# A change to a kernel

A Trainium2 kernel in raw Bass. Each change is traced through the code before it is run; then its result is given, and at the end why.

## The inputs

The reference program's inputs, by name, type and shape:

~~~text
x: float32 [8, 128, 128]
cond_512: float32 [8, 64]
L0_cond_W_dec: float32 [64, 3870]
L0_cond_b_dec: float32 [3870]
L0_cond_V: float32 [30, 128]
L0_ffn_q_w: float32 [128, 128]
L0_ffn_q_b: float32 [128]
L0_ffn_k_w: float32 [128, 64]
L0_ffn_k_b: float32 [64]
L0_ffn_v_w: float32 [128, 64]
L0_ffn_v_b: float32 [64]
L0_ffn_o_w: float32 [128, 128]
L0_ffn_o_b: float32 [128]
L0_ffn_router_w: float32 [128, 8]
L0_ffn_router_b: float32 [8]
L0_ffn_w1: float32 [8, 128, 256]
L0_ffn_b1: float32 [8, 256]
L0_ffn_w2: float32 [8, 256, 128]
L0_ffn_b2: float32 [8, 128]
L1_cond_k_aff_w: float32 [128, 64]
L1_cond_k_aff_b: float32 [128]
L1_cond_k_w: float32 [128, 128]
L1_cond_k_b: float32 [128]
L1_cond_o_aff_w: float32 [128, 64]
L1_cond_o_aff_b: float32 [128]
L1_cond_o_w: float32 [128, 128]
L1_cond_o_b: float32 [128]
L1_ffn_router_w: float32 [8, 128]
L1_ffn_w1: float32 [8, 128, 512]
L1_ffn_w2: float32 [8, 512, 128]
~~~

## The kernel

This version passes the check below. Parts that the changes do not touch are left out, as marked.

~~~python
from contextlib import ExitStack
import concourse.bass as bass
from concourse import mybir
BATCH, SEQ, D = 8, 128, 128
TOK = BATCH * SEQ
HALF = 512
HALVES = TOK // HALF
PER_HALF = HALF // SEQ
COND = 64
RANK = 30
HEADS, KPH = 16, 4
GROUPS = HEADS // 4
E = 8
CHUNKS = (256 // 128, 512 // 128)
H1, D1 = 16, D // 16
NEAR = H1 // 2 + 1
MOE_SCALE = 0.3
DEMOD_EPS = 1e-8
TOP_EPS = 1e-8
F32 = mybir.dt.float32
FR = mybir.dt.float32r
F16 = mybir.dt.float16
ALU = mybir.AluOpType
ACT = mybir.ActivationFunctionType
AX = mybir.AxisListType
def columns(*fields):
    at, found = 0, {}
    for name, width in fields:
        found[name] = (at, at + width)
        at += width
    return found, at
ROWS = 32
COND_AT, COND_W = columns(("cond", ROWS), ("ubias", 128), ("kaff", D), ("oaff", D), ("wdec", ROWS * D))
QKV = 3 * HEADS * KPH
PROJ_AT, PROJ_W = columns(("vt", 128), ("w", QKV), ("bias", QKV), ("one", 1), ("mq", 1), ("mk", 1), ("vrep", 128), ("ident", 128))
CONST_AT, CONST_W = columns(
    ("ident", 128), ("wk", D), ("wk_t", D), ("wo_t", D), ("kb", D), ("ow", D), ("rw0", E), ("rw1", E),
    ("rb", BATCH * E), ("rank", BATCH * E), ("b1", E * CHUNKS[0]), ("ob0", 1), ("ob1", 1))
JOBS = [(layer, e, half) for layer in range(2) for e in range(E) for half in range(HALVES)]
CHUNK_LIST = [(j, fc) for j, (layer, _, _) in enumerate(JOBS) for fc in range(CHUNKS[layer])]
FIRST_CHUNK = {j: c for c, (j, fc) in enumerate(CHUNK_LIST) if fc == 0}
END_CHUNK = {j: c + 1 for c, (j, fc) in enumerate(CHUNK_LIST)}
JOBS_PER_LAYER = E * HALVES
WARM_UP = 14
B2_AFTER = (0, 1)
LAG = 2
def program(nc, cond_pack, proj_pack, x_t, const_pack, sel_pack, w_layer0, w_layer1, out):
    with ExitStack() as ctx:
        def sb(name, shape, dt=F32):
            return ctx.enter_context(nc.sbuf_tensor(name, shape, dt))
        def sem(name):
            return ctx.enter_context(nc.semaphore(name))
        bank = [ctx.enter_context(nc.psum_tensor(f"bank{i}", [128, 512], F32)) for i in range(8)]
        early = sb("early", [128, COND_W])
        condp = early[0:COND + 1, :]
        ao = early[:, 0:TOK]
        projp = sb("projp", [128, PROJ_W])
        g = sb("g", [128, 3, 512])
# ... lines 59 to 63 left out
        def C(name):
            a, b = CONST_AT[name]
            return const[:, a:b]
        def PP(name):
            a, b = PROJ_AT[name]
            return projp[:, a:b]
        def CP(name):
            a, b = COND_AT[name]
            return condp[:, a:b]
        ones_at = sb("ones_at", [128, GROUPS, 32])
        zeros = sb("zeros", [128, 512], F16)
        eps = sb("eps", [128, 1])
        ident16 = sb("ident16", [128, 128], F16)
# ... lines 77 to 90 left out
        negm = sb("negm", [128, 2, GROUPS, 128], F16)
        rz = sb("rz", [128, SEQ])
        newton = sb("newton", [128, SEQ])
        xhs = sb("xhs", [128, TOK])
        mo = sb("mo", [128, TOK])
        mo_hi = sb("mo_hi", [128, TOK], FR)
        mo_lo = sb("mo_lo", [128, TOK], FR)
# ... lines 98 to 106 left out
        parts = sb("parts", [128, BATCH, 2 * E], FR)
        comb_t = sb("comb_t", [16, HALVES, HALF], FR)
        style = sb("style", [128, 2, BATCH])
        style2 = sb("style2", [128, 2, BATCH])
        wsq = sb("wsq", [128, 2, D])
        demod_step = sb("demod_step", [128, 2 * BATCH])
        demod = sb("demod", [128, 2, BATCH])
        wmod = sb("wmod", [128, BATCH, D])
        kx2 = val[:, 0:4, :].rearrange("p a b -> p (a b)").rearrange("p (b c) -> p b c", b=BATCH)
        gram = val[:, 4:6, :].rearrange("p t (s h) -> p t s h", s=H1)
        amat = val[:, 6:8, :].rearrange("p i (t s h) -> p i t s h", t=2, s=H1)
        dots = early[:, 0:2 * NEAR * D]
        att_t = early[:, 2 * NEAR * D:2 * NEAR * D + 2 * SEQ].rearrange("p (i c) -> p i c", i=2)
        diag = g[:, 0:2, :].rearrange("p a b -> p (a b)").rearrange("p (b c) -> p b c", b=BATCH)
        prod = probs[:, :, :, :].rearrange("p i a b -> p i (a b)")
        small = sb("small", [128, 2, 2, 2, H1])
        def view(t, first, dims):
            a = t[:, ...] if not isinstance(t, bass.AP) else t
            return bass.AP(tensor=a.tensor, offset=a.offset + first, ap=[list(a.ap[0]), *[list(x) for x in dims]])
        def u_copy(blk, n):
            return (urep[:, :, blk, :].rearrange("p b (c k) -> p b c k", c=4)[:, :, :, 4 * n:4 * n + 4],
                    view(bank[4 + n], 0, [[1, BATCH], [32, 4], [128, 4]]))
        ld_proj, ld_cond, ld_x, ld_const = sem("ld_proj"), sem("ld_cond"), sem("ld_x"), sem("ld_const")
        ld_w = [sem("ld_w_even"), sem("ld_w_odd")]
        stored = sem("stored")
        zeros_made, consts_made, sel_done = sem("zeros_made"), sem("consts_made"), sem("sel_done")
        wstack_mm, wstack_done = sem("wstack_mm"), sem("wstack_done")
        u_mm, u_rows, u_tr, u_done, u_copied = sem("u_mm"), sem("u_rows"), sem("u_tr"), sem("u_done"), sem("u_copied")
        style_mm, ubias_done, style_done = sem("style_mm"), sem("ubias_done"), sem("style_done")
        demod_mm, demod_log, demod_read, demod_done, diag_done = (
            sem("demod_mm"), sem("demod_log"), sem("demod_read"), sem("demod_done"), sem("diag_done"))
        wmod_mm, wmod_done, wsq_done, val_clear = sem("wmod_mm"), sem("wmod_done"), sem("wsq_done"), sem("val_clear")
        t_mm, t_hi, t_done = sem("t_mm"), sem("t_hi"), sem("t_done")
        proj_mm, k_hi, k_done, v_done, hs_done = sem("proj_mm"), sem("k_hi"), sem("k_done"), sem("v_done"), sem("hs_done")
        q_mm, q_hi, s1_mm, mx_done = sem("q_mm"), sem("q_hi"), sem("s1_mm"), sem("mx_done")
        negm_mm, q_done, s2_mm, exp_done = sem("negm_mm"), sem("q_done"), sem("s2_mm"), sem("exp_done")
        av_mm, log_done, inv_done, ao_done = sem("av_mm"), sem("log_done"), sem("inv_done"), sem("ao_done")
        mo_mm, mo_done, mo_split = sem("mo_mm"), sem("mo_done"), sem("mo_split")
        rt_mm, rt_sub, rt_exp, parts_done = sem("rt_mm"), sem("rt_sub"), sem("rt_exp"), sem("parts_done")
        parts_tr, comb_done, comb_two, b2_mm, acc_init = (
            sem("parts_tr"), sem("comb_done"), sem("comb_two"), sem("b2_mm"), sem("acc_init"))
        w_done, h_mm, gelu_done, hi_done, lo_done, y_mm = (
            sem("w_done"), sem("h_mm"), sem("gelu_done"), sem("hi_done"), sem("lo_done"), sem("y_mm"))
        cb_mm, cb_read, weighted_done, acc_done, x1_done = (
            sem("cb_mm"), sem("cb_read"), sem("weighted_done"), sem("acc_done"), sem("x1_done"))
        kx_dup = sem("kx_dup")
        kx_mm, kx_done, sub_done, soft_exp, a_done, prod_near, prod_far = (
            sem("kx_mm"), sem("kx_done"), sem("sub_done"), sem("soft_exp"), sem("a_done"), sem("prod_near"), sem("prod_far"))
        att_mm, att_read = sem("att_mm"), sem("att_read")
        out_done, mo_tile, mo_tile_read, acc_zero = sem("out_done"), sem("mo_tile"), sem("mo_tile_read"), sem("acc_zero")
        dve_chain, pool_chain = sem("dve_chain"), sem("pool_chain")
        block = ctx.enter_context(nc.Block())
        def weight_slot(k):
            return 512 * (k % 6) if k < E else 1024 * ((k - E + 1) % 3)
        def slot_free(k):
            if k < E:
                return k - 6 if k >= 6 else None
            return {0: 3, 1: 5, 2: 7}.get(k - E, k - 3)
        UNITS = [(kind, half, i) for half in range(HALVES)
                 for kind, n in (("k", GROUPS), ("v", half), ("hs", 1)) for i in range(n)]
        PROJ_BANKS = [3, 4, 5, 6, 7]
        def unit_free(u):
            kind = UNITS[u][0]
            n = sum(1 for x in UNITS[:u + 1] if x[0] == kind)
            return {"k": k_done, "v": v_done, "hs": hs_done}[kind], n
        @block.sync
        def _(sp):
# ... lines 174 to 178 left out
            for k in range(2 * E):
# ... lines 180 to 184 left out
                sp.dma_start(raw[:, k % 2, 0:width], w[:, e, :]).then_inc(ld_w[k % 2], 16)
            for half in range(HALVES):
                sp.wait_ge(out_done, half + 1)
                sp.dma_start(out[:, half * HALF:(half + 1) * HALF],
                             xhs[:, half * HALF:(half + 1) * HALF]).then_inc(stored, 16)
            sp.wait_ge(stored, 16 * HALVES)
        @block.tensor
        def _(pe):
            def mm(dst, lhs, rhs, start=True, stop=True, **kw):
                return nc.tensor.matmul(dst, lhs, rhs, start=start, stop=stop, **kw)
            pe.wait_ge(zeros_made, 1)
            for _ in range(WARM_UP):
                mm(bank[7][:], zeros[:, 0:128], zeros[:])
            pe.wait_ge(ld_cond, 16)
            a = COND_AT["wdec"][0]
# ... lines 200 to 223 left out
            for u, (kind, half, i) in enumerate(UNITS):
# ... lines 225 to 228 left out
                dst = bank[PROJ_BANKS[u % len(PROJ_BANKS)]]
                tokens = slice(half * HALF, (half + 1) * HALF)
                if kind == "k":
                    m = mm(dst[:], wst[:, 1, 128 * i:128 * (i + 1)], ts[:, tokens])
                elif kind == "v":
                    for b in range(BATCH):
                        m = mm(dst[:, 64 * b:64 * (b + 1)], ts[:, SEQ * b:SEQ * (b + 1)], wc[:, 128:192])
                else:
                    m = mm(dst[:], vst[:], ts[:, tokens])
                m.then_inc(proj_mm, 1)
# ... lines 239 to 243 left out
            def queries(b):
                if b >= 2:
                    pe.wait_ge(q_done, b - 1)
                for G in range(GROUPS):
                    m = mm(bank[1 + b % 2][:, 128 * G:128 * (G + 1)], wst[:, 0, 128 * G:128 * (G + 1)],
                           ts[:, SEQ * b:SEQ * (b + 1)], start=G == 0, stop=False, skip_group_check=True)
                m.then_inc(q_mm, 1)
            def first_scores(b, r):
                if b >= 1:
                    pe.wait_ge(exp_done, 4 * (b - 1) + r + 1)
                rows = slice(32 * r, 32 * r + 8)
                for G in range(GROUPS):
                    m = mm(bank[3 + r][:, 128 * G:128 * (G + 1)], hi16[rows, b % 2, 128 * G:128 * (G + 1)],
                           kop[rows, G, SEQ * b:SEQ * (b + 1)], tile_position=(32 * r, 0))
                m.then_inc(s1_mm, 1)
            queries(0)
# ... lines 260 to 264 left out
            def minus_max(b):
                pe.wait_ge(mx_done, 4 * (b + 1))
                for G in range(GROUPS):
                    m = mm(bank[1 + b % 2][:, 128 * G:128 * (G + 1)], negm[:, b % 2, G, :], ident16[:],
                           start=False, stop=G == GROUPS - 1, skip_group_check=True)
                m.then_inc(negm_mm, 1)
            def sums(b, G):
                cols = slice(128 * G, 128 * (G + 1))
                flags = dict(start=G == 0, stop=G == GROUPS - 1, skip_group_check=True)
                for r in range(4):
                    h = 4 * G + r
                    mm(bank[7][32 * r:32 * r + 32, 0:SEQ], val[:, b, 32 * h:32 * h + 32],
                       probs[:, b % 2, r, cols], tile_position=(0, 32 * r), **flags)
                for r in range(4):
                    m = mm(bank[0][32 * r:32 * r + 32, 0:SEQ], ones_at[:, G, :],
                           probs[:, b % 2, r, cols], tile_position=(0, 32 * r), **flags)
                if G == GROUPS - 1:
                    m.then_inc(av_mm, 1)
            def output_projection(half):
                pe.wait_ge(ao_done, PER_HALF * (half + 1))
                pe.wait_ge(ld_const, 32)
                mm(bank[1 + half][:], C("ow"), ao[:, half * HALF:(half + 1) * HALF]).then_inc(mo_mm, 1)
            minus_max(0)
            for b in range(BATCH):
                if b + 1 < BATCH:
                    queries(b + 1)
                pe.wait_ge(q_done, b + 1)
                for r in range(4):
                    rows = slice(32 * r, 32 * r + 32)
                    for G in range(GROUPS):
                        m = mm(bank[3 + r][:, 128 * G:128 * (G + 1)], kop[rows, G, SEQ * b:SEQ * (b + 1)],
                               qop[rows, b % 2, 128 * G:128 * (G + 1)], tile_position=(32 * r, 0))
                    m.then_inc(s2_mm, 1)
                if b + 1 < BATCH:
                    pe.wait_ge(q_hi, b + 2)
                if b + 1 < BATCH:
                    for r in range(4):
                        first_scores(b + 1, r)
                if b >= 1:
                    pe.wait_ge(ao_done, b)
                else:
                    pe.wait_ge(v_done, 1)
                    pe.wait_ge(demod_done, 1)
                pe.wait_ge(exp_done, 4 * (b + 1))
                sums(b, 0)
                sums(b, 1)
                sums(b, 2)
                if b + 1 < BATCH:
                    minus_max(b + 1)
                else:
                    output_projection(0)
                sums(b, 3)
            output_projection(1)
            def route(layer):
                for half in range(HALVES):
                    if layer == 0:
                        pe.wait_ge(mo_done, half + 1)
                    else:
                        pe.wait_ge(mo_tile_read, PER_HALF * (half + 1))
                    if layer == 0 and half == 0:
                        pe.wait_ge(ao_done, BATCH)
                    for t in range(half * PER_HALF, (half + 1) * PER_HALF):
                        m = mm(bank[0][:, E * t:E * (t + 1)], mo[:, SEQ * t:SEQ * (t + 1)], C(f"rw{layer}"))
                m.then_inc(rt_mm, 1)
                if layer == 0:
                    pe.wait_ge(diag_done, 1)
                    for b in range(BATCH):
                        m = mm(bank[5 + b // PER_HALF][:, SEQ * (b % PER_HALF):SEQ * (b % PER_HALF + 1)],
                               C("wk"), diag[:, b, :])
                    m.then_inc(wmod_mm, 1)
                pe.wait_ge(parts_done, layer + 1)
                for half in range(HALVES):
                    for t in range(PER_HALF):
                        m = nc.tensor.transpose(bank[(0, 7)[half]][0:16, 128 * t:128 * (t + 1)],
                                                parts[:, half * PER_HALF + t, :].bitcast(F32), C("ident"))
                    m.then_inc(parts_tr, 1)
            def slots(k, first, count):
                base = weight_slot(k) + 128 * first
                return slice(base, base + 128 * count)
            def first_product(c):
# ... lines 345 to 348 left out
                    if j >= 2:
                        pe.wait_ge(cb_read, j - 1)
                    mm(bank[5 + j % 2][:], sel[:, 128 * e:128 * (e + 1)], comb_t[:, half, :]).then_inc(cb_mm, 1)
                    pe.wait_ge(w_done, k + 1)
                if c >= 3:
                    pe.wait_ge(gelu_done, c - 2)
                tokens = slice(half * HALF, (half + 1) * HALF)
                at = slots(k, fc, 1)
                dst = bank[1 + c % 3][:]
                if layer == 0 and c < 2:
                    pe.wait_ge(mo_done, HALVES)
                mm(dst, w_hi[:, at], mo_hi[:, tokens], stop=False)
                mm(dst, w_hi[:, at], mo_lo[:, tokens], start=False, stop=False)
                mm(dst, w_lo[:, at], mo_hi[:, tokens], start=False).then_inc(h_mm, 1)
            def second_product(c):
                j, fc = CHUNK_LIST[c]
                layer, e, half = JOBS[j]
                k = layer * E + e
                n = CHUNKS[layer]
                if fc == 0 and j >= 2:
                    pe.wait_ge(weighted_done, j - 1)
                pe.wait_ge(lo_done, c + 1)
# ... lines 371 to 375 left out
            def experts(layer):
                first, end = FIRST_CHUNK[layer * JOBS_PER_LAYER], END_CHUNK[(layer + 1) * JOBS_PER_LAYER - 1]
                pe.wait_ge(mo_split, HALVES * (layer + 1))
                pe.wait_ge(comb_done, layer + 1)
                pe.wait_ge(comb_two, layer + 1)
                pe.wait_ge(wmod_done, 1)
                pe.wait_ge(sel_done, 1)
                for c in range(first, end + LAG):
                    if c < end:
                        first_product(c)
                    if c - LAG >= first:
                        second_product(c - LAG)
                    if layer == 0 and c in B2_AFTER:
                        half = B2_AFTER.index(c)
                        if half == 1:
                            pe.wait_ge(acc_init, 1)
                        mm(bank[0][:], selp[:, E * 128:], comb_t[:, half, :].bitcast(F32)).then_inc(b2_mm, 1)
            route(0)
            experts(0)
            for half in range(HALVES):
                pe.wait_ge(x1_done, half + 1)
                if half == 0:
                    pe.wait_ge(wmod_done, 1)
                for b in range(half * PER_HALF, (half + 1) * PER_HALF):
                    m = mm(bank[1 + half][:, SEQ * (b % PER_HALF):SEQ * (b % PER_HALF + 1)],
                           x1[:, SEQ * b:SEQ * (b + 1)], wmod[:, b, :])
                m.then_inc(kx_mm, 1)
            def output(b):
                pe.wait_ge(att_read, b + 1)
                if b >= 2:
                    pe.wait_ge(mo_tile_read, b - 1)
                mm(bank[5 + b % 2][:, 0:SEQ], C("wo_t"), att_t[:, b % 2, :]).then_inc(mo_tile, 1)
            for b in range(BATCH):
                if b >= 2:
                    pe.wait_ge(att_read, b - 1)
                pe.wait_ge(prod_near, b + 1)
                for s in range(H1):
                    if s == NEAR:
                        pe.wait_ge(prod_far, b + 1)
                    m = mm(bank[3 + b % 2][:, 0:128], prod[:, b % 2, 128 * s:128 * (s + 1)], C("ident"),
                           start=s == 0, stop=s == H1 - 1)
                m.then_inc(att_mm, 1)
                if b >= 1:
                    output(b - 1)
            output(BATCH - 1)
            route(1)
            experts(1)
        @block.scalar
        def _(act):
            def activate(dst, src, func, **kw):
                return nc.scalar.activation(dst, src, func, **kw)
            nc.scalar.preload_act_table_set("natural_log_exp_and_others")
            act.wait_ge(u_mm, 2)
            activate(urows[:, 512:1024], bank[2][:], ACT.Copy).then_inc(u_rows, 1)
            act.wait_ge(u_tr, 8)
            for blk in range(4):
                ins = activate(*u_copy(blk, 1), ACT.Copy)
            ins.then_inc(u_copied, 1)
            act.wait_ge(ubias_done, 1)
            for b in range(BATCH):
                if b % PER_HALF == 0:
                    act.wait_ge(t_mm, b // PER_HALF + 1)
                activate(ts[:, SEQ * b:SEQ * (b + 1)],
                         bank[1 + b // PER_HALF][:, SEQ * (b % PER_HALF):SEQ * (b % PER_HALF + 1)],
                         ACT.Identity, bias=ubias[:, b:b + 1]).then_inc(t_hi, 1)
            nk = 0
            for u, (kind, half, i) in enumerate(UNITS):
                src = bank[PROJ_BANKS[u % len(PROJ_BANKS)]][:]
                if kind == "hs":
                    continue
                act.wait_ge(proj_mm, u + 1)
                if kind == "k":
                    if nk >= 2:
                        act.wait_ge(k_done, nk - 1)
                    activate(hi16[:, nk % 2, :], src, ACT.Copy).then_inc(k_hi, 1)
                    nk += 1
                else:
                    act.wait_ge(val_clear, 1)
                    for G in range(GROUPS):
                        ins = activate(view(val[:], (128 + KPH) * G, [[512, BATCH], [32, 4], [1, KPH]]),
                                       view(src, 4 * KPH * G, [[HEADS * KPH, BATCH], [KPH, 4], [1, KPH]]), ACT.Copy)
                    ins.then_inc(v_done, 1)
            def query_parts(b):
                act.wait_ge(q_mm, b + 1)
                if b < 2:
                    act.wait_ge(k_done, GROUPS * HALVES)
                else:
                    act.wait_ge(q_done, b - 1)
                activate(hi16[:, b % 2, :], bank[1 + b % 2][:], ACT.Copy).then_inc(q_hi, 1)
            def inverse_sums(b):
                act.wait_ge(av_mm, b + 1)
                if b >= 1:
                    act.wait_ge(ao_done, b)
                activate(rz[:], bank[0][:, 0:SEQ], ACT.Ln).then_inc(log_done, 1)
                act.wait_ge(log_done, b + 1)
                activate(rz[:], rz[:], ACT.Exp, scale=-1.0).then_inc(inv_done, 1)
            query_parts(0)
            act.wait_ge(demod_mm, 1)
            flat = demod[:].rearrange("p w b -> p (w b)")
            activate(flat, bank[0][:, 32:48], ACT.Ln, bias=eps[:]).then_inc(demod_log, 1)
            act.wait_ge(demod_log, 1)
            activate(flat, flat, ACT.Exp, scale=-0.5).then_inc(demod_read, 1)
            for b in range(BATCH):
                if b + 1 < BATCH:
# ... lines 480 to 482 left out
                for r in range(4):
                    act.wait_ge(s2_mm, 4 * b + r + 1)
                    if b >= 2 and r == 0:
                        act.wait_ge(av_mm, b - 1)
                    activate(probs[:, b % 2, r, :], bank[3 + r][:], ACT.Exp,
                             scale=float(KPH) ** -0.5).then_inc(exp_done, 1)
            inverse_sums(BATCH - 1)
            def soft(q):
                act.wait_ge(sub_done, q + 1)
                pair = amat[:, q % 2, :, :, :].rearrange("p t s h -> p (t s h)")
                activate(pair, pair, ACT.Exp, scale=float(D1) ** -0.5).then_inc(soft_exp, 1)
            def block_output(b):
                act.wait_ge(mo_tile, b + 1)
                activate(mo[:, SEQ * b:SEQ * (b + 1)], bank[5 + b % 2][:, 0:SEQ],
                         ACT.Identity, scale=demod[:, 1, b:b + 1], bias=C("ob1")).then_inc(mo_tile_read, 1)
            def routing(layer):
                act.wait_ge(rt_sub, layer + 1)
                activate(rt[:, 1, :, :], rt[:, 0, :, :], ACT.Exp).then_inc(rt_exp, 1)
            def second_weights(layer):
                act.wait_ge(parts_tr, HALVES * (layer + 1))
                activate(comb_t[:, 1, :], bank[7][0:16, :], ACT.Copy).then_inc(comb_two, 1)
            def experts(layer):
                for c in range(FIRST_CHUNK[layer * JOBS_PER_LAYER], END_CHUNK[(layer + 1) * JOBS_PER_LAYER - 1]):
                    j, fc = CHUNK_LIST[c]
                    _, e, half = JOBS[j]
                    act.wait_ge(h_mm, c + 1)
                    if c >= 3:
                        act.wait_ge(lo_done, c - 2)
                    if layer == 0:
                        a = CONST_AT["b1"][0] + CHUNKS[0] * e + fc
                        activate(g[:, c % 3, :], bank[1 + c % 3][:], ACT.Gelu, bias=const[:, a:a + 1]).then_inc(gelu_done, 1)
                    else:
                        activate(g[:, c % 3, :], bank[1 + c % 3][:], ACT.Gelu).then_inc(gelu_done, 1)
                    act.wait_ge(gelu_done, c + 1)
                    if c >= 3:
                        act.wait_ge(y_mm, c - 2)
                    activate(g_hi[:, c % 3, :], g[:, c % 3, :], ACT.Copy).then_inc(hi_done, 1)
                    if fc == 0:
                        act.wait_ge(cb_mm, j + 1)
                        if j >= 2:
                            act.wait_ge(weighted_done, j - 1)
                        activate(cbs[:, j % 2, :], bank[5 + j % 2][:], ACT.Copy).then_inc(cb_read, 1)
                    if layer == 0 and c in B2_AFTER:
                        half = B2_AFTER.index(c)
                        act.wait_ge(b2_mm, half + 1)
                        activate(acc[:, half * HALF:(half + 1) * HALF], bank[0][:], ACT.Copy).then_inc(acc_init, 1)
            for half in range(HALVES):
                act.wait_ge(mo_mm, half + 1)
                activate(mo[:, half * HALF:(half + 1) * HALF], bank[1 + half][:], ACT.Identity,
                         bias=C("ob0")).then_inc(mo_done, 1)
            routing(0)
            act.wait_ge(wmod_mm, 1)
            for b in range(BATCH):
                ins = activate(wmod[:, b, :], bank[5 + b // PER_HALF][:, SEQ * (b % PER_HALF):SEQ * (b % PER_HALF + 1)],
                               ACT.Copy, scale=style[:, 0, b:b + 1])
            ins.then_inc(wmod_done, 1)
            second_weights(0)
            experts(0)
            for half in range(HALVES):
                act.wait_ge(kx_done, half + 1)
                rows = kx2[:, half * PER_HALF:(half + 1) * PER_HALF, :]
                activate(rows[:, :, 128:256], rows[:, :, 0:128], ACT.Copy).then_inc(kx_dup, 1)
                if half == 0:
                    soft(0)
            for b in range(BATCH):
                if b % 2 == 0 and b + 2 < BATCH:
                    soft(b // 2 + 1)
                act.wait_ge(att_mm, b + 1)
                if b >= 2:
                    act.wait_ge(mo_tile, b - 1)
                activate(att_t[:, b % 2, :], bank[3 + b % 2][:, 0:128], ACT.Copy,
                         scale=style[:, 1, b:b + 1]).then_inc(att_read, 1)
                if b >= 1:
                    block_output(b - 1)
            block_output(BATCH - 1)
            routing(1)
            second_weights(1)
            experts(1)
        @block.vector
        def _(dve):
            v = nc.vector
            linked = [0]
            def link(ins):
                ins.then_inc(dve_chain, 1)
                linked[0] += 1
                dve.wait_ge(dve_chain, linked[0])
            v.memset(zeros[:], 0.0).then_inc(zeros_made, 1)
            v.memset(negm[:], 0.0)
            v.memset(eps[:], DEMOD_EPS)
# ... lines 572 to 579 left out
            dve.wait_ge(wstack_mm, 1)
            link(v.tensor_tensor(wfull[:], bank[3][:, 0:QKV], PP("bias"), ALU.add))
            v.tensor_copy(ident16[:], PP("ident")).then_inc(consts_made, 1)
            dve.wait_ge(u_tr, 8)
# ... lines 584 to 600 left out
            for b in range(BATCH):
                dve.wait_ge(t_hi, PER_HALF * (b // PER_HALF + 1))
                cols = slice(SEQ * b, SEQ * (b + 1))
                ins = v.scalar_tensor_tensor(
                    ts[64:128, cols], bank[1 + b // PER_HALF][64:128, SEQ * (b % PER_HALF):SEQ * (b % PER_HALF + 1)],
                    ubias[64:128, b:b + 1], ts[64:128, cols].bitcast(F32), ALU.add, ALU.subtract)
                if b % PER_HALF == PER_HALF - 1:
                    ins.then_inc(t_done, 1)
            nk = 0
            for u, (kind, half, i) in enumerate(UNITS):
                src = bank[PROJ_BANKS[u % len(PROJ_BANKS)]][:]
                tokens = slice(half * HALF, (half + 1) * HALF)
                if kind == "k":
                    nk += 1
                    dve.wait_ge(k_hi, nk)
                    v.scalar_tensor_tensor(kop[:, i, tokens], hi16[:, (nk - 1) % 2, :], PP("mk"), src,
                                           ALU.mult, ALU.add).then_inc(k_done, 1)
                elif kind == "hs":
                    dve.wait_ge(proj_mm, u + 1)
                    v.tensor_tensor(xhs[:, tokens], src, xT[:, tokens], ALU.add).then_inc(hs_done, 1)
            def normalise(b):
                dve.wait_ge(inv_done, b + 1)
                link(v.tensor_tensor(newton[:], bank[0][:, 0:SEQ], rz[:], ALU.mult))
                link(v.scalar_tensor_tensor(newton[:], newton[:], 2.0, rz[:], ALU.subtract, ALU.mult))
                v.scalar_tensor_tensor(ao[:, SEQ * b:SEQ * (b + 1)], bank[7][:, 0:SEQ], -1.0, newton[:],
                                       ALU.mult, ALU.mult).then_inc(ao_done, 1)
            def split_output(layer, half):
                tokens = slice(half * HALF, (half + 1) * HALF)
                if layer == 0:
                    dve.wait_ge(mo_done, half + 1)
                else:
                    dve.wait_ge(mo_tile_read, PER_HALF * (half + 1))
                link(v.tensor_copy(mo_hi[:, tokens], mo[:, tokens]))
                v.tensor_tensor(mo_lo[:, tokens], mo[:, tokens], mo_hi[:, tokens].bitcast(F32),
                                ALU.subtract).then_inc(mo_split, 1)
            def demodulation():
                flat = demod[:].rearrange("p w b -> p (w b)")
                dve.wait_ge(demod_read, 1)
                link(v.tensor_tensor(demod_step[:], flat, flat, ALU.mult))
                link(v.scalar_tensor_tensor(demod_step[:], bank[0][:, 32:48], DEMOD_EPS, demod_step[:], ALU.add, ALU.mult))
                link(v.tensor_scalar(demod_step[:], demod_step[:], -0.5, 1.5, ALU.mult, ALU.add))
                v.tensor_tensor(flat, flat, demod_step[:], ALU.mult).then_inc(demod_done, 1)
                dve.wait_ge(demod_done, 1)
                for b in range(BATCH):
                    ins = v.tensor_scalar(diag[:, b, :], PP("ident"), demod[:, 0, b:b + 1], None, ALU.mult)
                ins.then_inc(diag_done, 1)
            for b in range(BATCH):
                for r in range(4):
                    dve.wait_ge(s1_mm, 4 * b + r + 1)
                    if b >= 2 and r == 0:
                        dve.wait_ge(negm_mm, b - 1)
                    v.tensor_reduce(negm[:, b % 2, :, 32 * r + 16:32 * r + 17],
# ... lines 653 to 661 left out
                    normalise(b - 1)
            dve.wait_ge(ld_const, 32)
            v.tensor_copy(sel[:], selp[:, 0:E * 128]).then_inc(sel_done, 1)
            split_output(0, 0)
            normalise(BATCH - 1)
            def routing(layer):
                wide = [128, BATCH, E]
                logits, p, one, key, two, rest = (rt[:, i, :, :] for i in (2, 1, 3, 4, 5, 6))
                top, inv, most, second, total = (rs[:, i, :, :] for i in (0, 1, 2, 3, 4))
                src = bank[0][:, 0:BATCH * E].rearrange("p (t e) -> p t e", t=BATCH)
                rank = C("rank").rearrange("p (t e) -> p t e", t=BATCH)
                def pick(dst, values, largest):
                    link(v.tensor_tensor(key, values, largest.to_broadcast(wide), ALU.is_equal))
                    link(v.tensor_tensor(key, key, rank, ALU.mult))
                    link(v.tensor_reduce(most, key, AX.X, ALU.max))
                    link(v.tensor_tensor(dst, key, most.to_broadcast(wide), ALU.is_equal))
                dve.wait_ge(rt_mm, layer + 1)
                if layer == 0:
                    link(v.tensor_tensor(logits, src, C("rb").rearrange("p (t e) -> p t e", t=BATCH), ALU.add))
                else:
                    link(v.tensor_copy(logits, src))
                link(v.tensor_reduce(top, logits, AX.X, ALU.max))
                v.tensor_tensor(rt[:, 0, :, :], logits, top.to_broadcast(wide), ALU.subtract).then_inc(rt_sub, 1)
                split_output(layer, 1)
                dve.wait_ge(rt_exp, layer + 1)
                link(v.tensor_reduce(total, p, AX.X, ALU.add))
                link(v.tensor_reduce(top, p, AX.X, ALU.max))
                pick(one, p, top)
                link(v.scalar_tensor_tensor(rest, one, -2.0, p, ALU.mult, ALU.add))
                link(v.tensor_reduce(second, rest, AX.X, ALU.max))
                pick(two, rest, second)
                link(v.tensor_tensor(one, one, two, ALU.add))
                v.tensor_tensor(one, one, p, ALU.mult)
                link(v.tensor_tensor(inv, top, second, ALU.add))
                if layer == 0:
                    link(v.scalar_tensor_tensor(inv, total, TOP_EPS, inv, ALU.mult, ALU.add))
                link(v.reciprocal(inv, inv))
                link(v.tensor_tensor(one, one, inv.to_broadcast(wide), ALU.mult))
                link(v.tensor_copy(parts[:, :, 0:E], one))
                v.tensor_tensor(parts[:, :, E:2 * E], one, parts[:, :, 0:E].bitcast(F32),
                                ALU.subtract).then_inc(parts_done, 1)
                dve.wait_ge(parts_tr, layer * HALVES + 1)
                v.tensor_copy(comb_t[:, 0, :], bank[0][0:16, :]).then_inc(comb_done, 1)
            def weigh(j):
                dve.wait_ge(y_mm, END_CHUNK[j])
                dve.wait_ge(cb_read, j + 1)
                if j >= 2:
                    dve.wait_ge(acc_done, j - 1)
                v.tensor_tensor(weighted[:, j % 2, :], bank[(4, 7)[j % 2]][:], cbs[:, j % 2, :],
                                ALU.mult).then_inc(weighted_done, 1)
            def experts(layer):
                first, end = FIRST_CHUNK[layer * JOBS_PER_LAYER], END_CHUNK[(layer + 1) * JOBS_PER_LAYER - 1]
                for c in range(first, end + LAG):
                    if c < end:
                        dve.wait_ge(hi_done, c + 1)
                        if c >= 3:
                            dve.wait_ge(y_mm, c - 2)
                        v.tensor_tensor(g_lo[:, c % 3, :], g[:, c % 3, :], g_hi[:, c % 3, :].bitcast(F32),
                                        ALU.subtract).then_inc(lo_done, 1)
                    d = c - LAG
                    if first <= d and END_CHUNK[CHUNK_LIST[d][0]] == d + 1:
                        weigh(CHUNK_LIST[d][0])
            routing(0)
# ... lines 725 to 730 left out
            def keys(half):
                dve.wait_ge(kx_mm, half + 1)
                v.tensor_tensor(kx2[:, half * PER_HALF:(half + 1) * PER_HALF, 0:128],
                                bank[1 + half][:].rearrange("p (t c) -> p t c", t=PER_HALF),
                                view(C("kb"), 0, [[0, PER_HALF], [1, 128]]), ALU.add).then_inc(kx_done, 1)
            def scores(q):
                i = q % 2
# ... lines 738 to 779 left out
            for half in range(HALVES):
                tokens = slice(half * HALF, (half + 1) * HALF)
                dve.wait_ge(acc_done, 2 * JOBS_PER_LAYER)
                v.tensor_tensor(xhs[:, tokens], acc[:, tokens], x1[:, tokens], ALU.add).then_inc(out_done, 1)
        @block.gpsimd
        def _(pool):
            p = nc.gpsimd
            p.memset(val[:], 0.0).then_inc(val_clear, 1)
            def split_weights(k):
                if k >= 2 * E:
                    return
                width = 2 * CHUNKS[k // E] * 128
                pool.wait_ge(ld_w[k % 2], 16 * (k // 2 + 1))
                if slot_free(k) is not None:
                    pool.wait_ge(y_mm, END_CHUNK[slot_free(k) * HALVES + HALVES - 1])
                at = slice(weight_slot(k), weight_slot(k) + width)
                p.tensor_copy(w_hi[:, at], raw[:, k % 2, 0:width]).then_inc(pool_chain, 1)
                pool.wait_ge(pool_chain, k + 1)
                p.tensor_tensor(w_lo[:, at], raw[:, k % 2, 0:width], w_hi[:, at].bitcast(F32),
                                ALU.subtract).then_inc(w_done, 1)
            def accumulate(j):
                half = JOBS[j][2]
                tokens = slice(half * HALF, (half + 1) * HALF)
                pool.wait_ge(weighted_done, j + 1)
                if j >= 1:
                    pool.wait_ge(acc_done, j)
                p.tensor_tensor(acc[:, tokens], acc[:, tokens], weighted[:, j % 2, :], ALU.add).then_inc(acc_done, 1)
            def layer_of_experts(layer):
                for e in range(E):
                    k = layer * E + e
                    if layer == 0 and e in (1, 2, 4, 6):
                        split_weights({1: 6, 2: 7, 4: 8, 6: 9}[e])
                    elif layer == 1:
                        split_weights(k + 2)
                    for half in range(HALVES):
                        accumulate(k * HALVES + half)
            for k in range(6):
                split_weights(k)
                if k == 0:
                    pool.wait_ge(ld_const, 32)
                    for w, name in enumerate(("wk_t", "wo_t")):
                        p.tensor_tensor(wsq[:, w, :], C(name), C(name), ALU.mult).then_inc(wsq_done, 1)
            pool.wait_ge(acc_init, HALVES)
            layer_of_experts(0)
            pool.wait_ge(x1_done, HALVES)
            p.memset(acc[:], 0.0).then_inc(acc_zero, 1)
            for b in range(BATCH):
                i = b % 2
# ... lines 828 to 830 left out
                p.tensor_tensor(prod[:, i, NEAR * 128:].rearrange("p (s h d) -> p s h d", s=H1 - NEAR, h=H1),
                                view(amat[:, b // 2 % 2, b % 2, :, :], H1 * NEAR, [[H1, H1 - NEAR], [1, H1], [0, D1]]),
                                view(kx2[:, b, :], D1 * (H1 - 1), [[-D1, H1 - NEAR], [D1, H1], [1, D1]]),
                                ALU.mult).then_inc(prod_far, 1)
            pool.wait_ge(acc_zero, 1)
            layer_of_experts(1)
def kernel(**inputs):
# ... lines 838 to 854 left out
    V = t["L0_cond_V"]
# ... lines 856 to 858 left out
    def first_columns(q):
        return q.reshape(-1, HEADS, 2 * KPH)[:, :, :KPH].reshape(-1, HEADS * KPH)
    w_qkv = np.concatenate([first_columns(t["L0_ffn_q_w"]), t["L0_ffn_k_w"], t["L0_ffn_v_w"]], 1)
    bias = np.zeros((4, 32, QKV), f32)
# ... lines 863 to 869 left out
    ow = np.zeros((4, 32, D), f32)
# ... lines 871 to 874 left out
    rank = np.tile(np.arange(E, 0, -1).astype(f32), (128, BATCH))
    const_pack = np.concatenate([
        np.eye(128, dtype=f32), t["L1_cond_k_w"], t["L1_cond_k_w"].T, t["L1_cond_o_w"].T,
        np.tile(t["L1_cond_k_b"], (128, 1)), ow.reshape(128, D),
        t["L0_ffn_router_w"], t["L1_ffn_router_w"].T, np.tile(t["L0_ffn_router_b"], (128, BATCH)), rank,
# ... lines 880 to 883 left out
    sel_pack = np.concatenate([sel.reshape(16, E * 128), np.tile(t["L0_ffn_b2"], (2, 1))], 1)
    def expert_weights(w1, w2, chunks):
        return np.concatenate([w1.transpose(1, 0, 2), w2.reshape(E, chunks, 128, D).transpose(2, 0, 1, 3)
                               .reshape(128, E, chunks * D)], 2)
# ... lines 888 to 895 left out
    for name, a in arrays.items():
        a = np.ascontiguousarray(a)
        feed[f"in_{name}"] = a
        args.append(nc.dram_tensor(f"in_{name}", a.shape, mybir.dt.from_np(a.dtype), kind="ExternalInput").ap())
    args.append(nc.dram_tensor("out_t", (D, TOK), F32, kind="ExternalOutput").ap())
# ... lines 901 to 904 left out
~~~

## The check

Each version is built for the chip and then run in the instruction-level simulator with its race detector on. The run must end, and the outputs must be finite and agree with the reference within bounds. A version can fail by a data race, a semaphore race, a deadlock, NaN or inf, wrong values, a read of memory that it has not written, or a refusal by the build. The simulator fills memory that was never written with NaN and refuses most reads of bytes that still belong to an earlier tile.

## Change 1, to the kernel above

~~~diff
--- before.py
+++ after.py
@@ -42,7 +42,9 @@
 END_CHUNK = {j: c + 1 for c, (j, fc) in enumerate(CHUNK_LIST)}
 JOBS_PER_LAYER = E * HALVES
 WARM_UP = 14
-B2_AFTER = (0, 1)
+B2_AFTER = (4, 6)
+ROUTING_FILL = 12
+LOGIT_BANK = (3, 7)
 LAG = 2
 def program(nc, cond_pack, proj_pack, x_t, const_pack, sel_pack, w_layer0, w_layer1, out):
     with ExitStack() as ctx:
@@ -153,7 +155,7 @@
         kx_mm, kx_done, sub_done, soft_exp, a_done, prod_near, prod_far = (
             sem("kx_mm"), sem("kx_done"), sem("sub_done"), sem("soft_exp"), sem("a_done"), sem("prod_near"), sem("prod_far"))
         att_mm, att_read = sem("att_mm"), sem("att_read")
-        out_done, mo_tile, mo_tile_read, acc_zero = sem("out_done"), sem("mo_tile"), sem("mo_tile_read"), sem("acc_zero")
+        out_done, acc_zero = sem("out_done"), sem("acc_zero")
         dve_chain, pool_chain = sem("dve_chain"), sem("pool_chain")
         block = ctx.enter_context(nc.Block())
         def weight_slot(k):
@@ -280,10 +282,15 @@
                            probs[:, b % 2, r, cols], tile_position=(0, 32 * r), **flags)
                 if G == GROUPS - 1:
                     m.then_inc(av_mm, 1)
-            def output_projection(half):
-                pe.wait_ge(ao_done, PER_HALF * (half + 1))
+            def output_projection(b):
+                pe.wait_ge(ao_done, b + 1)
                 pe.wait_ge(ld_const, 32)
-                mm(bank[1 + half][:], C("ow"), ao[:, half * HALF:(half + 1) * HALF]).then_inc(mo_mm, 1)
+                mm(bank[0][:, SEQ:2 * SEQ], C("ow"), ao[:, SEQ * b:SEQ * (b + 1)]).then_inc(mo_mm, 1)
+            def logits(layer, t):
+                pe.wait_ge(mo_done, layer * BATCH + t + 1)
+                m = mm(bank[LOGIT_BANK[layer]][:, E * t:E * (t + 1)], mo[:, SEQ * t:SEQ * (t + 1)], C(f"rw{layer}"))
+                if t == BATCH - 1:
+                    m.then_inc(rt_mm, 1)
             minus_max(0)
             for b in range(BATCH):
                 if b + 1 < BATCH:
@@ -302,6 +309,8 @@
                         first_scores(b + 1, r)
                 if b >= 1:
                     pe.wait_ge(ao_done, b)
+                    if b >= 2:
+                        pe.wait_ge(mo_done, b - 1)
                 else:
                     pe.wait_ge(v_done, 1)
                     pe.wait_ge(demod_done, 1)
@@ -311,27 +320,23 @@
                 sums(b, 2)
                 if b + 1 < BATCH:
                     minus_max(b + 1)
-                else:
-                    output_projection(0)
+                if b >= 1:
+                    output_projection(b - 1)
                 sums(b, 3)
-            output_projection(1)
+            for t in range(BATCH - 1):
+                logits(0, t)
+            output_projection(BATCH - 1)
+            logits(0, BATCH - 1)
             def route(layer):
-                for half in range(HALVES):
-                    if layer == 0:
-                        pe.wait_ge(mo_done, half + 1)
-                    else:
-                        pe.wait_ge(mo_tile_read, PER_HALF * (half + 1))
-                    if layer == 0 and half == 0:
-                        pe.wait_ge(ao_done, BATCH)
-                    for t in range(half * PER_HALF, (half + 1) * PER_HALF):
-                        m = mm(bank[0][:, E * t:E * (t + 1)], mo[:, SEQ * t:SEQ * (t + 1)], C(f"rw{layer}"))
-                m.then_inc(rt_mm, 1)
                 if layer == 0:
                     pe.wait_ge(diag_done, 1)
                     for b in range(BATCH):
                         m = mm(bank[5 + b // PER_HALF][:, SEQ * (b % PER_HALF):SEQ * (b % PER_HALF + 1)],
                                C("wk"), diag[:, b, :])
                     m.then_inc(wmod_mm, 1)
+                pe.wait_ge(rt_exp, layer + 1)
+                for _ in range(ROUTING_FILL):
+                    mm(bank[4][:], zeros[:, 0:128], zeros[:])
                 pe.wait_ge(parts_done, layer + 1)
                 for half in range(HALVES):
                     for t in range(PER_HALF):
@@ -355,8 +360,6 @@
                 tokens = slice(half * HALF, (half + 1) * HALF)
                 at = slots(k, fc, 1)
                 dst = bank[1 + c % 3][:]
-                if layer == 0 and c < 2:
-                    pe.wait_ge(mo_done, HALVES)
                 mm(dst, w_hi[:, at], mo_hi[:, tokens], stop=False)
                 mm(dst, w_hi[:, at], mo_lo[:, tokens], start=False, stop=False)
                 mm(dst, w_lo[:, at], mo_hi[:, tokens], start=False).then_inc(h_mm, 1)
@@ -403,8 +406,8 @@
             def output(b):
                 pe.wait_ge(att_read, b + 1)
                 if b >= 2:
-                    pe.wait_ge(mo_tile_read, b - 1)
-                mm(bank[5 + b % 2][:, 0:SEQ], C("wo_t"), att_t[:, b % 2, :]).then_inc(mo_tile, 1)
+                    pe.wait_ge(mo_done, BATCH + b - 1)
+                mm(bank[5 + b % 2][:, 0:SEQ], C("wo_t"), att_t[:, b % 2, :]).then_inc(mo_mm, 1)
             for b in range(BATCH):
                 if b >= 2:
                     pe.wait_ge(att_read, b - 1)
@@ -417,7 +420,11 @@
                 m.then_inc(att_mm, 1)
                 if b >= 1:
                     output(b - 1)
+                if b >= 2:
+                    logits(1, b - 2)
             output(BATCH - 1)
+            logits(1, BATCH - 2)
+            logits(1, BATCH - 1)
             route(1)
             experts(1)
         @block.scalar
@@ -462,9 +469,13 @@
                 else:
                     act.wait_ge(q_done, b - 1)
                 activate(hi16[:, b % 2, :], bank[1 + b % 2][:], ACT.Copy).then_inc(q_hi, 1)
+            def first_output(b):
+                act.wait_ge(mo_mm, b + 1)
+                activate(mo[:, SEQ * b:SEQ * (b + 1)], bank[0][:, SEQ:2 * SEQ], ACT.Identity, bias=C("ob0")).then_inc(mo_done, 1)
             def inverse_sums(b):
                 act.wait_ge(av_mm, b + 1)
                 if b >= 1:
+                    first_output(b - 1)
                     act.wait_ge(ao_done, b)
                 activate(rz[:], bank[0][:, 0:SEQ], ACT.Ln).then_inc(log_done, 1)
                 act.wait_ge(log_done, b + 1)
@@ -492,9 +503,9 @@
                 pair = amat[:, q % 2, :, :, :].rearrange("p t s h -> p (t s h)")
                 activate(pair, pair, ACT.Exp, scale=float(D1) ** -0.5).then_inc(soft_exp, 1)
             def block_output(b):
-                act.wait_ge(mo_tile, b + 1)
+                act.wait_ge(mo_mm, BATCH + b + 1)
                 activate(mo[:, SEQ * b:SEQ * (b + 1)], bank[5 + b % 2][:, 0:SEQ],
-                         ACT.Identity, scale=demod[:, 1, b:b + 1], bias=C("ob1")).then_inc(mo_tile_read, 1)
+                         ACT.Identity, scale=demod[:, 1, b:b + 1], bias=C("ob1")).then_inc(mo_done, 1)
             def routing(layer):
                 act.wait_ge(rt_sub, layer + 1)
                 activate(rt[:, 1, :, :], rt[:, 0, :, :], ACT.Exp).then_inc(rt_exp, 1)
@@ -526,16 +537,14 @@
                         half = B2_AFTER.index(c)
                         act.wait_ge(b2_mm, half + 1)
                         activate(acc[:, half * HALF:(half + 1) * HALF], bank[0][:], ACT.Copy).then_inc(acc_init, 1)
-            for half in range(HALVES):
-                act.wait_ge(mo_mm, half + 1)
-                activate(mo[:, half * HALF:(half + 1) * HALF], bank[1 + half][:], ACT.Identity,
-                         bias=C("ob0")).then_inc(mo_done, 1)
+            first_output(BATCH - 1)
             routing(0)
             act.wait_ge(wmod_mm, 1)
             for b in range(BATCH):
                 ins = activate(wmod[:, b, :], bank[5 + b // PER_HALF][:, SEQ * (b % PER_HALF):SEQ * (b % PER_HALF + 1)],
                                ACT.Copy, scale=style[:, 0, b:b + 1])
             ins.then_inc(wmod_done, 1)
+            nc.scalar.preload_act_table_set("gelu_and_others")
             second_weights(0)
             experts(0)
             for half in range(HALVES):
@@ -549,13 +558,14 @@
                     soft(b // 2 + 1)
                 act.wait_ge(att_mm, b + 1)
                 if b >= 2:
-                    act.wait_ge(mo_tile, b - 1)
+                    act.wait_ge(mo_mm, BATCH + b - 1)
                 activate(att_t[:, b % 2, :], bank[3 + b % 2][:, 0:128], ACT.Copy,
                          scale=style[:, 1, b:b + 1]).then_inc(att_read, 1)
                 if b >= 1:
                     block_output(b - 1)
             block_output(BATCH - 1)
             routing(1)
+            nc.scalar.preload_act_table_set("gelu_and_others")
             second_weights(1)
             experts(1)
         @block.vector
@@ -626,10 +636,7 @@
                                        ALU.mult, ALU.mult).then_inc(ao_done, 1)
             def split_output(layer, half):
                 tokens = slice(half * HALF, (half + 1) * HALF)
-                if layer == 0:
-                    dve.wait_ge(mo_done, half + 1)
-                else:
-                    dve.wait_ge(mo_tile_read, PER_HALF * (half + 1))
+                dve.wait_ge(mo_done, layer * BATCH + PER_HALF * (half + 1))
                 link(v.tensor_copy(mo_hi[:, tokens], mo[:, tokens]))
                 v.tensor_tensor(mo_lo[:, tokens], mo[:, tokens], mo_hi[:, tokens].bitcast(F32),
                                 ALU.subtract).then_inc(mo_split, 1)
@@ -668,7 +675,7 @@
                 wide = [128, BATCH, E]
                 logits, p, one, key, two, rest = (rt[:, i, :, :] for i in (2, 1, 3, 4, 5, 6))
                 top, inv, most, second, total = (rs[:, i, :, :] for i in (0, 1, 2, 3, 4))
-                src = bank[0][:, 0:BATCH * E].rearrange("p (t e) -> p t e", t=BATCH)
+                src = bank[LOGIT_BANK[layer]][:, 0:BATCH * E].rearrange("p (t e) -> p t e", t=BATCH)
                 rank = C("rank").rearrange("p (t e) -> p t e", t=BATCH)
                 def pick(dst, values, largest):
                     link(v.tensor_tensor(key, values, largest.to_broadcast(wide), ALU.is_equal))
~~~

### Trace

1. The diff, in order.
   - Constants: `B2_AFTER` becomes (4, 6); `ROUTING_FILL = 12` and `LOGIT_BANK = (3, 7)` are new.
   - Semaphores: `mo_tile` and `mo_tile_read` go; their counts move to `mo_mm` and `mo_done`, offset by BATCH.
   - PE: `output_projection(b)` now works per block into `bank[0][:, SEQ:2 * SEQ]`; `logits(layer, t)` writes bank 3 or 7.
   - PE block loop: a `mo_done` wait for b >= 2; `output_projection(b - 1)` goes between `sums(b, 2)` and `sums(b, 3)`.
   - PE `route`: logits move out; 12 filler matmuls go to bank 4 after `rt_exp`.
   - PE `first_product` loses a `mo_done` wait; `output` and the tail use the new counts.
   - ACT: `first_output(b)` reads bank 0 upper columns; two table preloads are added.
   - DVE: `split_output` waits on the merged `mo_done`; `src` follows `LOGIT_BANK`.

2. `mo_done` and `mo_mm` values. Layer 0 gives `mo_mm` 1..8 from eight `output_projection` calls, and layer 1 gives 9..16 from `output`. Only PE matmuls raise `mo_mm`, and only ACT activations raise `mo_done`. For layer 1, b = 0, `block_output` waits for 9; for b = 7 it waits for 16. `split_output(0, 0)` waits for 4, (0, 1) for 8, (1, 0) for 12, (1, 1) for 16. The counts agree.

3. Could the new waits cycle? At PE b = 2 the waits are `ao_done` >= 2 and `mo_done` >= 1. `mo_done` 1 comes from `first_output(0)` inside `inverse_sums(1)`, which needs `av_mm` 2 and `mo_mm` 1. Both are raised in PE iteration 1, the projection before `sums(1, 3)`. At b = 7, `mo_done` >= 6 comes from `inverse_sums(6)` in the same way. Where the ACT loop calls `inverse_sums` for earlier blocks is left out. The new PE wait asks for nothing later than the `ao_done` wait above it, as `first_output(b-1)` precedes `rz` in that same function. DVE's `split_output(0, 0)` precedes `normalise(7)` but needs only `first_output(3)`. No cycle shows.

4. Could engines meet in bank 0? `output_projection(0)` at b = 1 comes after `ao_done` >= 1, so ACT's Ln and DVE's `normalise(0)` have finished with the bank. `first_output(0)` reads after `av_mm` 2, raised on the last matmul of `sums(1, 3)`; the Trainium skill's tensor-engine page states that matmuls start and complete in program order. `sums(2, 0)` then waits for `mo_done` 1. DVE's read follows `inv_done`, later on ACT than the read by `first_output`. At the end, `output_projection(7)` waits for `ao_done` 8. Bank access is ordered.

5. Does the projection respect the accumulation already open in that bank? `sums(b, G)` issues, for each r, `bank[0][32 * r:32 * r + 32, 0:SEQ]` with `start=G == 0` and `stop=G == GROUPS - 1`. The group therefore runs over G = 0, 1, 2, 3. The new call falls after G = 2:
   `mm(bank[0][:, SEQ:2 * SEQ], C("ow"), ao[...])`
   Its `mm` defaults are `start=True, stop=True`, and it writes 128 partitions, all four quadrants of bank 0. The columns are disjoint, but the Trainium skill's PSUM page states that a starting matmul clears the written bits of the whole 2 KiB bank on every quadrant it writes, not merely its own columns. The next non-starting matmul then overwrites where the bit is clear.

6. Does this code itself show a bank-wide clear? `queries(b)` uses `start=G == 0` on columns 0..127 only, and `start=False` for columns 128..511. `minus_max` left bits set on all 512 columns two blocks earlier. The later G columns are fresh only if the one start clears the whole bank. The passing version depends on this, so the simulator follows it too.

7. Trip b = 0: no projection, so `sums(0, 3)` adds correctly and `ao` for block 0 is sound. Trip b = 1: G = 0, 1, 2 leave their totals in bank 0, columns 0..127. `output_projection(0)` clears all bits there. `sums(1, 3)` in bank 0 has `start=False`, finds clear bits and overwrites all 32 rows of each quadrant with `ones_at[:, 3, :]` products. Trips 2 through 7 repeat this. Bank 7, the value sums, is untouched and keeps all four groups.

8. What do the overwritten rows hold? The V copy places group G at `(128 + KPH) * G`, which is column 4G inside each 32-wide head block, so head 4G + r owns rows 32r + 4G to 32r + 4G + 3. The initialisation of `ones_at` is left out, but separate softmax denominators require the G = 3 slice to be zero in columns 0..11; otherwise the passing version would add head 12 + r's sum into other heads. So rows 0..11 of each quadrant hold exactly 0 after the overwrite.

9. These zeros enter `activate(rz[:], bank[0][:, 0:SEQ], ACT.Ln)` with no bias. Ln(0) is minus infinity, Exp with scale -1 gives plus infinity, and DVE's `newton = bank[0] * rz` is 0 times infinity, a NaN. It passes to `ao` for block 1, and `output_projection(1)` contracts all 128 partitions of `ao`, so every channel of `mo` for that block is NaN.

10. The remaining places, starting with the logits. Layer 0 in bank 3 follows the `exp_done` >= 32 wait; layer 1 in bank 7 follows the layer 0 `weigh` reads through `x1_done`, whose producer is left out. The fillers in bank 4 come after the score reads and, in layer 1, after `att_read` 8. Transposes into bank 0 follow `logits(0, 7)`, which waited for `mo_done` 8. The lost `first_product` wait is covered by `mo_split` >= 2 in `experts`.

11. `B2_AFTER` = (4, 6): at c = 6 PE waits for `acc_init` 1, raised by ACT at c = 4. Pool's `accumulate(0)` needs `acc_init` 2, raised by ACT at c = 6. DVE's first need for `acc_done` is `weigh(2)`, at c = 7. No cycle. The preloads sit before Copy and Gelu work, and a table load changes no data.

12. Weighing. The clear in step 5 is fixed by PE program order and happens on every schedule from block 1 on. Zero denominators then give infinity and NaN rather than finite error. A check on the start inside an open group is conceivable, though the open matmuls carry `skip_group_check=True`; finite wrong values are a smaller alternative, should Ln of zero be finite. The forecast is NaN or inf, first in `rz` and `newton` of block 1.

Verdict before the run: it produces NaN or inf (chance of passing: 4 in 100).

### Result

The version produced NaN or inf.

~~~text
NonfiniteError: dt.float32@bank0_set:[[512, 128], [1, 128]]_acted has 14336 nonfinite elements, 87.5%
~~~

## Trying a fix

Steps 5 to 9 found it. Bank 0's 14336 nonfinite of 16384 elements are 112 whole rows; the 16 finite rows fit group 3's four per quadrant. The projection's start must fall outside the open `sums` group, so it moves behind `sums(b, 3)`.

~~~diff
--- before.py
+++ after.py
@@ -321,7 +321,7 @@
                 if b + 1 < BATCH:
                     minus_max(b + 1)
+                sums(b, 3)
                 if b >= 1:
                     output_projection(b - 1)
-                sums(b, 3)
             for t in range(BATCH - 1):
                 logits(0, t)
~~~

All four groups now add before the projection clears any bits, and clearing leaves the totals readable. `av_mm` now rises before the projection, but `inverse_sums(b)` calls `first_output(b - 1)` next, whose `mo_mm` wait keeps ACT, and DVE behind `inv_done`, out of bank 0. No wait is added. The remaining risk is a second fault that the NaN hid, such as in the moved logits, the fillers or the later `B2_AFTER`. Chance of passing: 86 in 100.

The patched version passed the check.

The run confirms that with the projection behind `sums(b, 3)` the outputs are finite and within bounds; it does not test each hunk alone, and the patched version was not run on a chip. It cures the fault. Given up is the projection's place before the last sums, where `av_mm` covered it; now its own `mo_mm` orders it before ACT's read. By the rule for the written bits, the call could instead keep its place with `start=False` and `skip_group_check=True`, except for block 7, where no new start has cleared the bits of its columns; this was not run.

## Why change 1 failed

The deciding rule is on the Trainium skill's PSUM page: a starting matmul clears the written bits of the whole 2 KiB bank on each quadrant it writes, but leaves the data. The earlier kernel was protected by projecting into `bank[1 + half]`, where no denominator group was open. On a chip the failing version would be harmed too: the page reports the clear and overwrite as measured on trn2, with no error raised.

The trace in hindsight. The cause was reached properly. Steps 5 and 7 decided it, and both hold: the starting projection inside the open group, then the overwrite from block 1.

Step 8 rested on the left-out filling of `ones_at` and claimed only rows 0..11 of each quadrant, 48 in all. The message's count is 112 rows, so rows 16..31 are likely zero as well, which that step did not exclude. The result settles that Ln of such rows is nonfinite and that no check on the open group stopped the version first. The later NaN in `newton` and `mo` was not reached.

The pass of the patched version supports the closures of steps 3, 10 and 11. The left-out producers remain unread.

To carry over. When a new matmul is placed in free columns of a PSUM bank, check whether an accumulation group is open in that bank and quadrant at that point of PE program order. Disjoint columns do not protect it from a starting matmul.
